# A change to a kernel

A Trainium2 kernel in Tile. Each change is traced through the code before it is run; then its result is given, and at the end why.

## The inputs

From the reference program:

~~~python
kernel_name = 'mk_conv_seq_d4_conv_nchw128_f8d26d'
~~~

The reference program's inputs, by name, type and shape:

~~~text
x: float32 [2, 128, 64, 64]
L0_conv_gn_w: float32 [128]
L0_conv_gn_b: float32 [128]
L0_conv_w_qkv: float32 [384, 128]
L0_conv_b_qkv: float32 [384]
L0_conv_w_proj: float32 [128, 128]
L0_conv_b_proj: float32 [128]
L1_conv_cv1_w: float32 [64, 128, 3, 3]
L1_conv_cv1_g: float32 [64]
L1_conv_cv1_b: float32 [64]
L1_conv_conv0_w: float32 [128, 64, 9, 9]
L1_conv_conv0_g: float32 [128]
L1_conv_conv0_b: float32 [128]
L1_conv_offx_w: float32 [18, 64, 3, 3]
L1_conv_offx_b: float32 [18]
L1_conv_offx_g: float32 [18]
L1_conv_offx_beta: float32 [18]
L1_conv_dscx_w: float32 [128, 64, 9]
L1_conv_dscx_b: float32 [128]
L1_conv_gnx_g: float32 [128]
L1_conv_gnx_b: float32 [128]
L1_conv_offy_w: float32 [18, 64, 3, 3]
L1_conv_offy_b: float32 [18]
L1_conv_offy_g: float32 [18]
L1_conv_offy_beta: float32 [18]
L1_conv_dscy_w: float32 [128, 64, 9]
L1_conv_dscy_b: float32 [128]
L1_conv_gny_g: float32 [128]
L1_conv_gny_b: float32 [128]
L1_conv_fuse_w: float32 [128, 384, 1, 1]
L1_conv_fuse_g: float32 [128]
L1_conv_fuse_b: float32 [128]
L2_conv_w1: float32 [128, 128, 3, 3]
L2_conv_b1: float32 [128]
L2_conv_w2: float32 [128, 128, 3, 3]
L2_conv_b2: float32 [128]
L3_conv_ln_w: float32 [128]
L3_conv_ln_b: float32 [128]
L3_conv_W_in: float32 [512, 128]
L3_conv_conv_w: float32 [256, 1, 4]
L3_conv_conv_b: float32 [256]
L3_conv_W_xp: float32 [40, 256]
L3_conv_W_dt: float32 [256, 8]
L3_conv_b_dt: float32 [256]
L3_conv_A_log: float32 [256, 16]
L3_conv_Dp: float32 [256]
L3_conv_W_out: float32 [128, 256]
L3_conv_W_fuse: float32 [128, 512]
L3_conv_b_fuse: float32 [128]
~~~

## The kernel

This version passes the check below. Parts that the changes do not touch are left out, as marked.

~~~python
from contextlib import ExitStack
import numpy as np
import concourse.bass as bass
import concourse.tile as tile
from concourse import mybir
from concourse.masks import make_identity
from concourse._compat import with_exitstack
F32 = mybir.dt.float32
F16 = mybir.dt.float16
BF16 = mybir.dt.bfloat16
F32R = mybir.dt.float32r
I32 = mybir.dt.int32
# ... lines 13 to 16 left out
P = 128
NB = 2
HW = 64
L = HW * HW
BLK = 512
NBLK = L // BLK
RB = BLK // HW
NH = 4
CH = P // NH
K9 = 9
KC = K9 // 2
HP = HW + 2
H8 = HW + 2 * KC
N_STATE = 16
# ... lines 31 to 42 left out
def interior(g, b, r0=0, rows=HW):
    return g.xa[:, b, 1 + r0 : 1 + r0 + rows, 1 : 1 + HW]
def columns(g, b, w0, n):
    return g.xa[:, b, 1 : 1 + HW, 1 + w0 : 1 + w0 + n].rearrange("p h w -> p w h")
def img(t):
    return t.rearrange("p (r w) -> p r w", w=HW)
def vec(g, name):
    i = VI[name]
    return g.vecs[:, i : i + 1]
# ... lines 52 to 74 left out
def layer0(g, I):
    nc, tc = g.nc, g.tc
    with ExitStack() as ctx:
# ... lines 78 to 92 left out
        with ExitStack() as pctx:
            pw = pctx.enter_context(tc.tile_pool(name="l0pw", bufs=1))
# ... lines 95 to 115 left out
            def group_norm(b):
# ... lines 117 to 124 left out
                for k in range(NBLK):
                    xv = interior(g, b, k * RB, RB)
# ... lines 127 to 142 left out
            def values(b, k):
                pv = psg.tile([P, BLK], F32, name="pm")
                for r in range(RB):
                    half = slice(64 * (r % 2), 64 * (r % 2) + 64)
                    nc.tensor.matmul(
                        pv[half, r // 2 * P : (r // 2 + 1) * P], g.xa[:, b, 1 + k * RB + r, 1 : 1 + HW], wv,
# ... lines 149 to 151 left out
                nc.scalar.copy(v32.rearrange("p c h d -> p (c h d)"), pv)
                dst = v3[b][:, 4 * k : 4 * k + 4]
                nc.scalar.copy(dst[:, :, :, 0:CH], v32)
                nc.gpsimd.tensor_sub(v32, v32, dst[:, :, :, 0:CH])
                nc.scalar.copy(dst[:, :, :, CH : 2 * CH], v32)
                return lambda: nc.gpsimd.tensor_sub(dst[:, :, :, 2 * CH : 3 * CH], v32, dst[:, :, :, CH : 2 * CH])
            with tc.manual_schedule():
                for b in range(NB):
                    group_norm(b)
                due = []
                for b in range(NB):
                    for k in range(NBLK):
                        for j in range(2):
                            f = rotated(b, k, j)
                            for f0 in due:
                                f0()
                            due = [f]
                        due.append(values(b, k))
                    if b == 0:
                        load_head(g, qd, kd, q4, k4, 0)
                for f0 in due:
                    f0()
            t4 = pw.tile([P, NB, 2], F32, name="t4")
# ... lines 175 to 181 left out
            hn = pw.tile([1, NB, 2, NH], F32, name="hn")
            nc.vector.tensor_copy(hn.rearrange("p b j h -> p (b j h)"), pn[0:1, : NB * 2 * NH])
            pr = pw.tile([1, NB, NH], F32, name="pr")
            nc.vector.tensor_mul(pr, hn[:, :, 0, :], hn[:, :, 1, :])
            ok = pw.tile([1, NB, NH], F32, name="ok")
            nc.vector.tensor_scalar(ok, pr, 81.0, None, ALU.is_lt)
            okm = pw.tile([1, 1], F32, name="okm")
# ... lines 189 to 195 left out
def load_head(g, qd, kd, q4, k4, n):
    b, h = divmod(n, NH)
    rows = slice(h * CH, (h + 1) * CH)
    src = kd[b][rows, :].rearrange("p (j r m) -> p j r m", r=4, m=P)
    for r in range(4):
        g.nc.sync.dma_start(k4[n % 2][r * CH : (r + 1) * CH], src[:, :, r, :])
        g.nc.sync.dma_start(q4[n % 2][r * CH : (r + 1) * CH, :], qd[b][rows, :])
def attend(g, v3, wpt, bo, qd, kd, q4, k4):
    nc, tc = g.nc, g.tc
    NS = L // P
    GR = 2
    with ExitStack() as ctx:
# ... lines 208 to 213 left out
        def scores(group):
            ps = pss.tile([P, GR, BLK], F32, name="ps")
            for i, (b, h, qb, kb) in enumerate(group):
                rows = slice((kb % 4) * CH, (kb % 4 + 1) * CH)
                nc.tensor.matmul(
                    ps[:, i, :], k4[h % 2][rows, kb // 4, :], q4[h % 2][rows, qb * BLK : (qb + 1) * BLK],
# ... lines 220 to 226 left out
        def weigh(group, e):
            nonlocal acc
            for i, (b, h, qb, kb) in enumerate(group):
                if kb == 0:
                    acc = psa.tile([P, BLK], F32, name="acc")
                nc.tensor.matmul(acc, v3[b][:, kb, h, :], e[:, i, :], start=(kb == 0), stop=(kb == NS - 1))
                if kb == NS - 1:
                    normalise(b, h, qb, acc)
                    if h == NH - 1:
                        done.append((b, qb))
        def normalise(b, h, qb, acc):
# ... lines 238 to 244 left out
            for j in range(3):
                rows = slice(32 * j, 32 * j + 32)
                nc.vector.tensor_tensor(parts[:, j, :], acc[rows], rec[rows], ALU.mult)
# ... lines 248 to 251 left out
        def project(b, qb):
            pp = pss.tile([P, GR, BLK], F32, name="ps")
            nc.tensor.matmul(pp[:, 0, :], wpt, att[b][:, qb * BLK : (qb + 1) * BLK], start=True, stop=True)
            xv = interior(g, b, qb * RB, RB)
            nc.vector.scalar_tensor_tensor(xv, img(pp[:, 0, :]), bo, xv, ALU.add, ALU.add)
        units = [
            (b, h, qb, kb) for b in range(NB) for h in range(NH) for qb in range(NBLK) for kb in range(NS)
        ]
        held, done = [], []
        for u in range(0, len(units), 4):
            if done and u % NS == 4 * 7:
                project(*done.pop(0))
            for i in range(u, u + 4, GR):
                held.append((units[i : i + GR], scores(units[i : i + GR])))
            if len(held) > 8 // GR:
                for i in range(u, u + 4, GR):
                    weigh(*held.pop(0))
# ... lines 269 to 275 left out
def attend_any(g, v3, wp3, bo, qd, kd, q4):
    nc, tc = g.nc, g.tc
    NS = L // P
    with ExitStack() as ctx:
        big = ctx.enter_context(tc.tile_pool(name="l0big", bufs=1))
        sm = ctx.enter_context(tc.tile_pool(name="l0sm", bufs=2))
        at = ctx.enter_context(tc.tile_pool(name="l0at", bufs=2))
# ... lines 283 to 287 left out
        for b in range(NB):
# ... lines 289 to 291 left out
            def scores(qt, h):
                rows = slice(h * CH, (h + 1) * CH)
                s16 = at.tile([P, L], F16, name="s16")
                mx = sm.tile([P, 4], F32, name="mx")
                for j in range(4):
                    ps = pss.tile([P, 2, BLK], F32, name="ps")
                    for i in range(2):
                        k0 = (2 * j + i) * BLK
                        nc.tensor.matmul(
                            ps[:, i, :],
                            qr[rows, qt * P : (qt + 1) * P],
                            kr[rows, k0 : k0 + BLK],
# ... lines 304 to 306 left out
                    nc.vector.tensor_scalar(
                        s16[:, j * 2 * BLK : (j + 1) * 2 * BLK],
                        ps.rearrange("p a b -> p (a b)"),
                        1.0, None, ALU.mult, ALU.max, accum_out=mx[:, j : j + 1],
# ... lines 311 to 315 left out
                nc.vector.tensor_scalar(nm, nm16, 8.0, None, ALU.add)
                e16 = at.tile([P, L], F16, name="e16s")
                return s16, nm, e16
            for qt in range(NS):
                aT = sm.tile([96, NH, P], F32, name="aT")
                for h in range(NH):
                    s16, nm, e16 = scores(qt, h)
                    nc.scalar.activation(e16, s16, AF.Exp, bias=nm)
                    pt = at.tile([P, NS, P], F16, name="pt")
# ... lines 325 to 331 left out
                    for s in range(NS):
                        nc.tensor.matmul(po, v3[b][:, s, h, :], pt[:, s, :], start=(s == 0), stop=(s == NS - 1))
# ... lines 334 to 336 left out
                    nc.vector.tensor_tensor(aT[:, h, :], po[0:96], rec, ALU.mult)
# ... lines 338 to 340 left out
                xv = interior(g, b, qt * 2, 2)
                nc.vector.scalar_tensor_tensor(xv, img(pp), bo, xv, ALU.add, ALU.add)
# ... lines 343 to 364 left out
def stem_and_wide(g, I, hz, fw):
    nc, tc = g.nc, g.tc
    RP = 16
    NP = HW // 2
    NQ = K9 // 3
    CW = (H8 - 2) // 2
    with ExitStack() as ctx:
        a = ctx.enter_context(tc.tile_pool(name="l1a", bufs=1))
        wk = ctx.enter_context(tc.tile_pool(name="l1awk", bufs=2))
# ... lines 374 to 376 left out
        w0 = a.tile([P, K9, NQ, 3, P], F32, name="w0")
# ... lines 378 to 383 left out
        for b in range(NB):
            nc.sync.dma_start(g.xs[b].rearrange("c (h w) -> c h w", w=HW), interior(g, b))
        w1 = a.tile([P, K9, NQ, P], F32, name="w1")
# ... lines 387 to 390 left out
        def wide_weights(t0):
            g0, g1, g2 = (w0[:, t0 : t0 + 3, :, x, :] for x in range(3))
            u = w1[:, t0 : t0 + 3]
            nc.vector.tensor_add(u, g0, g2)
            nc.vector.tensor_add(u, u, g1)
            nc.vector.tensor_scalar(u, u, 0.5, None, ALU.mult)
            nc.vector.tensor_sub(g1, u, g1)
        def stem(k):
            r0 = k * RB
            pc = ps.tile([P, BLK], F32, name="m")
            for t in range(9):
                dy, dx = divmod(t, 3)
                for b in range(NB):
                    nc.tensor.matmul(
                        pc[64 * b : 64 * b + 64, :], cw[:, t, :],
                        g.xa[:, b, r0 + dy : r0 + dy + RB, dx : dx + HW],
                        start=(t == 0), stop=(t == 8),
                    )
            nc.scalar.activation(
                hz[:, KC + r0 : KC + r0 + RB, KC : KC + HW], img(pc), AF.Gelu,
                bias=vec(g, "cv1_b"), scale=vec(g, "cv1_g"),
            )
            rows = hz[:, KC + r0 : KC + r0 + RB, :]
            for p in range(2):
                d = [rows[:, :, p + x : p + x + 2 * CW - 1 : 2] for x in range(3)]
                o = [t[:, p, r0 : r0 + RB, :] for t in comb]
# ... lines 417 to 419 left out
        def product(m, x, b, k):
            half = slice(64 * b, 64 * b + 64)
            for dy in sorted(range(K9), key=lambda d: abs(d - KC)):
                i0, i1 = max(0, KC - dy - k * RP), min(RP, HW + KC - dy - k * RP)
                for q in range(NQ):
                    x0 = 3 * q + (x > 0)
                    r0 = k * RP + i0 + dy - KC
                    src = comb[(0, 1, 2, 0)[x]][half, x0 % 2, r0 : r0 + i1 - i0, x0 // 2 : x0 // 2 + NP]
                    w = w1[half, dy, q, :] if x == 1 else w0[half, dy, q, (0, 0, 1, 2)[x], :]
                    yield lambda m=m, w=w, src=src, i0=i0, i1=i1, f=(dy == KC and q == 0), l=(dy == 2 * KC and q == NQ - 1): (
                        nc.tensor.matmul(m[:, i0 * NP : i1 * NP], w, src, start=f, stop=l)
                    )
        def fuse(k, o):
            for b in range(NB):
                for h in range(2):
                    pf = ps.tile([P, BLK], F32, name="m")
                    nc.tensor.matmul(pf, fw[:, 0, :], flat(o[b][:, h * RB : (h + 1) * RB, :]), start=True, stop=True)
                    xv = interior(g, b, k * RP + h * RB, RB)
                    if h:
                        nc.scalar.copy(xv, img(pf))
                    else:
                        nc.vector.tensor_copy(xv, img(pf))
        with tc.manual_schedule():
# ... lines 443 to 447 left out
            for k in range(HW // RP):
                m, y, o = {}, {}, {}
                for n, x in enumerate((1, 2, 0, 3)):
# ... lines 451 to 455 left out
                    for b in range(NB):
                        if x == 1:
                            m1 = wk.tile([P, BLK], F32, name=f"m1{b}", bufs=1)
                            nc.scalar.copy(m1, m[1, b])
                            y[b] = [wk.tile([P, BLK], F32, name=f"y{i}{b}") for i in range(2)]
                            y[b].append(m1)
                        elif x == 2:
                            nc.vector.tensor_add(y[b][0], y[b][2], m[2, b])
                            nc.vector.tensor_sub(y[b][1], y[b][2], m[2, b])
                        else:
# ... lines 466 to 468 left out
                            if x == 0:
                                o[b] = wk.tile([P, RP, HW], F32, name=f"o{b}", bufs=1)
                            nc.scalar.activation(
                                o[b][:, :, i::2], y[b][i].rearrange("p (r i) -> p r i", i=NP), AF.Silu,
                                bias=vec(g, "conv0_b"), scale=vec(g, "conv0_g"),
# ... lines 474 to 477 left out
            fuse(HW // RP - 1, ready)
def offsets(g, I, hz, pos):
    nc, tc = g.nc, g.tc
    with ExitStack() as ctx:
# ... lines 482 to 495 left out
        nc.vector.scalar_tensor_tensor(ob, ov[:, 0:1], ov[:, 1:2], ov[:, 2:3], ALU.mult, ALU.add)
        yt = a.tile([64, L], F32, name="yt")
        def conv(k):
            pc = ps.tile([P, BLK], F32, name="pc")
            for t in range(9):
                dy, dx = divmod(t, 3)
                x0 = KC - 1 + dx
                for e in range(2):
                    y0 = (k + e) * RB + KC - 1 + dy
# ... lines 505 to 509 left out
        def place(k, pc):
            th = sm.tile([P, BLK], F32, name="th")
            nc.scalar.activation(th, pc, AF.Tanh, bias=ob, scale=ov[:, 0:1])
# ... lines 513 to 518 left out
            for e in range(2):
                r0 = (k + e) * RB
                for di in range(2):
                    out = img(yt[32 * di : 32 * di + 32])
                    if di == 0:
                        out = out.rearrange("p w h -> p h w")
                    src = img(y0[64 * e + 32 * di : 64 * e + 32 * di + 32])
                    eng = nc.gpsimd if e else nc.vector
                    eng.tensor_scalar(out[:, r0 : r0 + RB, :], src, 0.0, HW - 1.0, ALU.max, ALU.min)
# ... lines 528 to 537 left out
def snakes(g, ctx, hz, pos, dsc, dsw, grp, fw):
    nc, tc = g.nc, g.tc
    CN = 4
    NT = KC
# ... lines 542 to 547 left out
    wk = ctx.enter_context(tc.tile_pool(name="l1wk", bufs=4))
    psb = ctx.enter_context(tc.tile_pool(name="l1psb", bufs=2, space=PSUM))
# ... lines 550 to 569 left out
    def positions(di, m):
        if di > 1:
            return
        hats[di, m] = wk.tile([P, 2, NT, CN, HW], F32, name="hats")
        for b in range(NB):
            for x in range(2):
                o = (32 * di + 9 * b + FAR * x) * L + m * CN * HW
                src = pos.rearrange("r x -> (r x)")[o : o + NT * (L - HW)].rearrange("(t x) -> t x", x=L - HW)
                nc.sync.dma_start(
                    hats[di, m][64 * b : 64 * b + 64, x].rearrange("p t i h -> p t (i h)"),
                    src[:, : CN * HW].partition_broadcast(64),
                )
    def hat(di, m):
        if di < 2:
            v = hats[di, m].rearrange("p x t i h -> p (x t i h)")
            nc.scalar.activation(v, v, AF.Abs, bias=vec(g, "npixel"))
            nc.vector.tensor_scalar(v, v, 1.0, 0.0, ALU.subtract, ALU.min)
    def sample(di, m, i):
        pf = [psf.tile([P, 2, NT, HW], F32, name="pf") for b in range(NB)]
        parts = []
        for j in range(2):
# ... lines 591 to 595 left out
            parts.append((j, t0, t1))
# ... lines 597 to 605 left out
        for b in range(NB):
# ... lines 607 to 610 left out
            for dst, src in todo:
                if b:
                    nc.vector.tensor_copy(dst, src)
                else:
                    nc.scalar.copy(dst, src)
    def convolve(di, j, st):
        acc = [psa.tile([P, RB, HW], F32, name=f"acd{b}") for b in range(NB)]
        for b in range(NB):
            half = slice(64 * b, 64 * b + 64)
            u0 = KC + j * RB
            src = (
# ... lines 622 to 624 left out
            nc.tensor.matmul(acc[b], dsc[half, di, :], src, start=True, stop=False)
        for b in range(NB):
            jobs = []
            for t in range(NT):
                i = 0
                while i < RB:
                    slot = (j * RB + i + t) % RING
                    n = min(RB - i, RING - slot)
                    jobs.append((t, i, i + n, slot))
# ... lines 634 to 640 left out
            nc.scalar.activation(o, flat(acc[b]), AF.Identity, bias=vec(g, f"dsc{'xy'[di]}_b"))
            nc.vector.bn_stats(st[:, b, j, :], o)
    def affine(di, st):
# ... lines 644 to 646 left out
        gamma, beta = (vec(g, f"gn{'xy'[di]}_{v}").to_broadcast([P, NB]) for v in "gb")
# ... lines 648 to 656 left out
        nc.scalar.activation(rs, pg[:, NB : 2 * NB], AF.Sqrt, bias=g.eps5)
# ... lines 658 to 662 left out
    def share(di, b, j, c):
        v = {}
        def silu():
            v["o"] = om.tile([P, BLK], F32, name="osil2")
            src = oraw[:, b, j * BLK : (j + 1) * BLK]
            nc.scalar.activation(v["o"], src, AF.Silu, bias=c[1][:, b : b + 1], scale=c[0][:, b : b + 1])
            v["p"] = psb.tile([P, BLK], F32, name="pb")
            nc.tensor.matmul(v["p"], fw[:, 1 + di, :], v["o"], start=True, stop=True)
        def add():
            v["f"] = columns(g, b, j * RB, RB) if di == 0 else interior(g, b, j * RB, RB)
            nc.vector.tensor_add(v["f"], v["f"], img(v["p"]))
            if di == 1:
                nc.scalar.activation(v["f"], v["f"], AF.Silu, bias=vec(g, "fuse_b"), scale=vec(g, "fuse_g"))
# ... lines 676 to 680 left out
        return silu, add, stats
    def in_turn(blocks):
        turns = []
        for n in range(len(blocks) + 2):
            turns.append([blocks[n - k][k] for k in range(3) if 0 <= n - k < len(blocks)])
        return turns
    with tc.manual_schedule():
# ... lines 688 to 692 left out
        for n in range(2 * NCH):
# ... lines 694 to 704 left out
                st0 = st
            if n == NCH:
                c = affine(0, st0)
                later = in_turn([share(0, b, j, c) for j in range(NBLK) for b in range(NB)])
            for _ in range(3):
                if later:
                    for f in later.pop(0):
                        f()
        c = affine(1, st)
        later = in_turn([share(1, b, j, c) for b in range(NB) for j in range(NBLK)])
        for fs in later:
            for f in fs:
                f()
def gate_stats(g, sm, b, st):
    nc = g.nc
    mv = sm.tile([P, 2], F32, name="mv2")
    nc.vector.bn_aggr(mv, st.rearrange("p k s -> p (k s)"))
    nc.vector.tensor_scalar(g.stat[:, b, 0:1], mv[:, 0:1], -1.0, None, ALU.mult)
# ... lines 723 to 828 stand in the diff
    ND = 3
    NNG = N_STATE // NJ
    HB = 3
    with ExitStack() as ctx:
        a = ctx.enter_context(tc.tile_pool(name="l3a", bufs=1))
        dr = ctx.enter_context(tc.tile_pool(name="l3dr", bufs=2, space=bass.MemoryType.DRAM))
        psd = ctx.enter_context(tc.tile_pool(name="l3psd", bufs=3, space=PSUM))
        psb = ctx.enter_context(tc.tile_pool(name="l3psb", bufs=2, space=PSUM))
        psy = ctx.enter_context(tc.tile_pool(name="l3psy", bufs=1, space=PSUM))
        psm = ctx.enter_context(tc.tile_pool(name="l3psm", bufs=2, space=PSUM))
        winz = a.tile([P, 2, P], F32, name="winz")
        nc.sync.dma_start(winz, I["winzT"])
        wxp = a.tile([P, 2, 40], F32, name="wxp")
        nc.sync.dma_start(wxp, I["wxpT"])
        wdt = a.tile([40, 2, P], F32, name="wdt")
        nc.sync.dma_start(wdt[32:40], I["wdtT"])
        am = a.tile([P, 2, 4, NNG], F32, name="am")
        nc.sync.dma_start(am, I["alog4"])
# ... lines 847 to 850 left out
        with ExitStack() as sctx:
# ... lines 852 to 856 left out
            for hf in range(2):
                pw = psb.tile([P, BLK], F32, name="pbc")
                nc.tensor.matmul(pw, wout[:, hf, :], wfu.rearrange("p d o -> p (d o)"), start=True, stop=True)
                nc.vector.tensor_copy(mt[:, hf].rearrange("p d o -> p (d o)"), pw)
            winx = st.tile([P, 2, P], F32, name="winx")
            nc.sync.dma_start(winx, I["winX"])
            for hf in range(2):
                pw = psb.tile([P, BLK], F32, name="pbc")
                for s in range(4):
                    ws = st.tile([P, P], F32, name="ws", bufs=2)
                    nc.vector.tensor_scalar(ws, winx[:, hf, :], vec(g, f"cw{hf}_{3 - s}"), None, ALU.mult)
                    nc.tensor.transpose(pw[:, s * P : (s + 1) * P], ws, g.ident)
                nc.vector.tensor_copy(wcs[:, hf].rearrange("p s o -> p (s o)"), pw)
        d4 = ctx.enter_context(tc.tile_pool(name="l3d4", bufs=2))
        wk = ctx.enter_context(tc.tile_pool(name="l3wk", bufs=4))
        up = ctx.enter_context(tc.tile_pool(name="l3u", bufs=2))
        ck = ctx.enter_context(tc.tile_pool(name="l3ck", bufs=2))
# ... lines 874 to 880 left out
        nc.vector.tensor_scalar(less, g.ident[0:32, 0:32], -1.0, None, ALU.mult)
# ... lines 882 to 885 left out
        for hf in range(2):
            nc.vector.tensor_scalar(ddp[:, hf, :], g.ident, vec(g, f"dp_{hf}"), None, ALU.mult)
# ... lines 888 to 890 left out
        def ln_mean(b, k):
            N[k, "mean"] = psm.tile([P, BLK], F32, name="pm3")
            nc.tensor.matmul(N[k, "mean"], onesm, interior(g, b, k * RB, RB), start=True, stop=True)
        def ln_square(b, k):
            if b == 0:
                t = wk.tile([P, 4, BLK], F32, name="db")
# ... lines 897 to 901 left out
            nc.vector.tensor_sub(img(xc), interior(g, b, k * RB, RB), img(N[k, "mean"]))
# ... lines 903 to 906 left out
        def ln_scale(b, k):
            nc.scalar.activation(N[k, "sq"], N[k, "var"], AF.Ln, bias=g.eps5)
            nc.scalar.activation(N[k, "sq"], N[k, "sq"], AF.Exp, scale=-0.5)
            nc.gpsimd.tensor_mul(N[k, "xc"], N[k, "xc"], N[k, "sq"])
        def ln_store(b, k):
            xn = xns[b]
            nc.scalar.activation(
                flat(xn[:, HB + k * RB : HB + (k + 1) * RB, :]), N[k, "xc"], AF.Identity, bias=vec(g, "ln_b"), scale=vec(g, "ln_w")
# ... lines 915 to 934 left out
        def window(blk, shift):
            b, nd, c = blk
            xn = xns[b]
            if dirs[nd][1]:
                r0 = HB - shift
                return xn[:, r0 : r0 + HW, c * RB : (c + 1) * RB].rearrange("p h w -> p w h")
            f0 = HB * HW + c * BLK - shift
            return flat(xn)[:, f0 : f0 + BLK]
        def shaped(blk, t):
            return img(t) if dirs[blk[1]][1] else t
# ... lines 945 to 950 left out
        def conv_silu(i):
            u = S[i]["u"] = up.tile([P, 2, BLK], F32, name="u")
            for hf in range(2):
                nc.scalar.activation(u[:, hf, :], S[i].pop(("pu", hf)), AF.Silu, bias=vec(g, f"cb_{hf}"))
            nc.scalar.preload_act_table_set("natural_log_exp_and_others")
        def zproj(i):
            S[i]["pz"] = []
            for hf in range(2):
                pz = psm.tile([P, BLK], F32, name="pm3")
                nc.tensor.matmul(shaped(blocks[i], pz), winz[:, hf, :], window(blocks[i], 0), start=True, stop=True)
                S[i]["pz"].append(pz)
        def zproj_silu(i):
            z = S[i]["z"] = up.tile([P, 2, BLK], F32, name="z")
            for hf, pz in enumerate(S[i].pop("pz")):
# ... lines 965 to 970 left out
        def xproj_copy(i):
            px = S[i].pop("px")
            S[i]["xd"] = ck.tile([40, BLK], F32, name="xd", bufs=1)
            nc.scalar.copy(S[i]["xd"], px[:40, :])
            bc = S[i]["bc"] = ck.tile([4 * N_STATE, BLK], F32R, name="bc")
            nc.scalar.copy(bc[0:32], px[0:32, :])
# ... lines 977 to 984 left out
        def rest_copy(i):
            nc.scalar.copy(S[i]["bc"][32:64], S[i].pop("pl")[0:32, :])
# ... lines 987 to 989 left out
        def softplus(i, hf):
            pdt = S[i].pop(("pdt", hf))
            dd = S[i]["dd", hf] = ck.tile([P, 2, BLK], F32, name="dd")
            nc.scalar.activation(dd[:, 1, :], pdt, AF.Abs, bias=vec(g, f"bdt_{hf}"))
            nc.scalar.activation(dd[:, 0, :], pdt, AF.Relu, bias=vec(g, f"bdt_{hf}"))
            nc.scalar.activation(dd[:, 1, :], dd[:, 1, :], AF.Exp, scale=-1.0)
            nc.scalar.activation(dd[:, 1, :], dd[:, 1, :], AF.Ln, bias=g.one)
# ... lines 997 to 1001 left out
        def spread_store(i, hf):
            S[i]["dx", hf] = dr.tile([P, 2, BLK], F32, name="dx")
            nc.sync.dma_start(S[i]["dx", hf], S[i].pop(("dd", hf)))
        def spread_load(i, hf):
            s_ = S[i]
            dx = s_.pop(("dx", hf))
            dd4 = d4.tile([P, 2, 4, BLK], F32, name="dd4")
            for x in range(2):
                src = dx[:, x, :].rearrange("(q c) t -> c q t", c=32)
                for j in range(NJ):
                    nc.sync.dma_start(dd4[32 * j : 32 * j + 32, x], src)
            s_["d4", hf] = dd4
        def weights(k):
# ... lines 1015 to 1018 left out
        def copies(i, x, ng):
            t = S[i][x, ng] = ck.tile([P, BLK], F32, name=f"{x}4_{ng}", bufs=1)
            r0 = NJ * ng + (N_STATE if x == "c" else 0)
            for j in range(NJ):
                nc.sync.dma_start(t[32 * j : 32 * j + 32], S[i]["bx"][r0 + j].partition_broadcast(32))
        def db_dve(k):
            i, hf, ng = groups[k]
            x, n = G[k], ND
            x["db"] = wk.tile([P, 4, BLK], F32, name="db")
            nc.vector.tensor_tensor(
                x["db"][:, :n, :], x.pop("pb").unsqueeze(1).to_broadcast([P, n, BLK]), S[i]["d4", hf][:, 1, :n, :], ALU.mult
            )
        def db_pool(k):
            i, hf, ng = groups[k]
            x, n = G[k], ND
            nc.gpsimd.tensor_tensor(
                x["db"][:, n:, :], S[i]["b", ng].unsqueeze(1).to_broadcast([P, 4 - n, BLK]), S[i]["d4", hf][:, 1, n:, :], ALU.mult
            )
        def expo(k, q):
            i, hf, ng = groups[k]
            da = psd.tile([P, BLK], F32, name="da")
            nc.scalar.activation(da, S[i]["d4", hf][:, 0, q, :], AF.Exp, scale=am[:, hf, q, ng : ng + 1])
            G[k]["da", q] = da
        def scan(k, q):
            i, hf, ng = groups[k]
            d0, d1 = G[k].pop(("da", q)), G[k]["db"][:, q, :]
            if dirs[blocks[i][1]][2]:
                d0, d1 = d0[:, ::-1], d1[:, ::-1]
            first = i % NBLK == 0
            nc.vector.tensor_tensor_scan(d1, d0, d1, 0.0 if first else hl[:, hf, ng, q, :], ALU.mult, ALU.add)
        def keep(k, h):
# ... lines 1050 to 1052 left out
            nc.scalar.copy(hl[:, hf, ng, qs], G[k]["db"][:, qs, last : last + 1])
# ... lines 1054 to 1068 left out
        def gate(i, hf):
            s_ = S[i]
            gt = s_["gt", hf] = ck.tile([P, BLK], F32, name="gt")
            nc.vector.tensor_tensor(gt, s_.pop(("y", hf)), s_["z"][:, hf, :], ALU.mult)
        def project(i):
# ... lines 1074 to 1076 left out
            s_["xv"] = columns(g, b, c * RB, RB) if dirs[nd][1] else interior(g, b, c * RB, RB)
            nc.tensor.matmul(img(pf), g.ident, s_["xv"], start=True, stop=False)
            for hf in range(2):
                nc.tensor.matmul(pf, mt[:, hf, dirs[nd][0], :], s_["gt", hf], start=False, stop=(hf == 1))
        def finish(i):
            b, nd, c = blocks[i]
            s_ = S.pop(i)
            if nd == 0:
                nc.scalar.activation(s_["xv"], img(s_["pf"]), AF.Identity, bias=vec(g, "b_fuse"))
            elif nd < 3:
                nc.scalar.copy(s_["xv"], img(s_["pf"]))
            else:
                res = ck.tile([P, BLK], F32, name="sq", bufs=1)
                nc.scalar.copy(res, s_["pf"])
# ... lines 1091 to 1101 left out
        def front_act(i, slot):
            if i < NBK:
                if slot == 0:
                    conv_silu(i)
                elif slot == 1:
                    xproj_copy(i)
                elif slot == 2:
                    softplus(i, 0)
                elif slot == 3:
                    softplus(i, 1)
                elif slot == 4:
                    rest_copy(i)
                elif slot == 5:
                    zproj_silu(i)
        def transfers(i, slot):
            if i < NBK:
                if slot == 2:
                    bc_store(i)
                elif slot == 4:
                    spread_store(i, 0)
                elif slot == 5:
# ... lines 1123 to 1130 left out
        def front_pe(i, slot):
            if i < NBK:
                if slot == 1:
                    xproj(i)
                elif slot == 2:
                    delta(i, 0)
                elif slot == 3:
                    delta(i, 1)
                elif slot == 4:
                    xproj_rest(i)
                elif slot == 5:
                    zproj(i)
            if i + 1 < NBK:
                if slot == 6:
                    begin(i + 1)
                elif slot == 7:
# ... lines 1147 to 1158 left out
        with tc.manual_schedule():
            tc.keep_in_program_order(nc.scalar.preload_act_table_set("natural_log_exp_and_others"))
            nc.scalar.activation(am, am, AF.Exp)
            nc.vector.tensor_scalar(am, am, -1.0, None, ALU.mult)
# ... lines 1163 to 1179 left out
            weights(0)
            weights(1)
# ... lines 1182 to 1187 left out
            for k in range(len(groups) + 6):
# ... lines 1189 to 1193 left out
                if k + 2 < len(groups):
                    weights(k + 2)
                for q in range(4):
# ... lines 1197 to 1202 left out
                    for j, hf in (((k - 5) // 8, 0), ((k - 9) // 8, 1)):
                        if q == 3 and 8 * j + 5 + 4 * hf == k and 0 <= j < NBK:
                            gate(j, hf)
# ... lines 1206 to 1215 left out
                if i >= 1 and i <= NBK:
                    if slot == 3:
                        project(i - 1)
                    elif slot == 4:
# ... lines 1220 to 1227 left out
def body(ctx, tc, I, out, layers=(0, 1, 2, 3), dump=None):
# ... lines 1229 to 1231 left out
    keep = ctx.enter_context(tc.tile_pool(name="keep", bufs=1))
    g.xa = keep.tile([P, NB, HP, HP], F32, name="xa")
    for b in range(NB):
        for k in range(4):
            src = I["x"][b, :, k * 2 * BLK : (k + 1) * 2 * BLK]
            nc.sync.dma_start(interior(g, b, k * 2 * RB, 2 * RB), src.rearrange("c (h w) -> c h w", w=HW))
    for e in (0, HP - 1):
        nc.gpsimd.memset(g.xa[:, :, e, :], 0.0)
        nc.gpsimd.memset(g.xa[:, :, 1 : HP - 1, e], 0.0)
    g.vecs = keep.tile([P, len(VEC)], F32, name="vecs")
    nc.scalar.dma_start(g.vecs, I["vecs"])
    g.ident = keep.tile([P, P], F32, name="ident")
    make_identity(nc, g.ident)
    cst = keep.tile([P, 4], F32, name="cst")
    for i, v in enumerate((1e-6, 1e-5, 1.0, 0.5)):
        nc.vector.memset(cst[:, i : i + 1], v)
    g.eps6, g.eps5, g.one, g.half = (cst[:, i : i + 1] for i in range(4))
    if 0 in layers:
# ... lines 1250 to 1256 stand in the diff
        g.gates = 1 in layers
        if 1 in layers:
            layer1(g, I)
        if 2 in layers:
            layer2(g, I)
        elif 1 in layers:
# ... lines 1263 to 1269 stand in the diff
        for b in range(NB):
            nc.sync.dma_start(out[b].rearrange("c (h w) -> c h w", w=HW), interior(g, b))
def _constants():
    dh = P // 2
    inv_freq = 1.0 / 10000.0 ** (np.arange(0, dh, 2, dtype=np.float32) / dh)
    f = np.arange(HW, dtype=np.float32)[:, None] * inv_freq[None, :]
    fh = np.broadcast_to(f[:, None, :], (HW, HW, P // 4))
    fw = np.broadcast_to(f[None, :, :], (HW, HW, P // 4))
    freqs = np.concatenate([fh, fw], axis=-1).reshape(L, dh)
    scale = 1.0 / np.sqrt(np.sqrt(CH))
    sign = np.tile(np.array([-1.0, 1.0], np.float32), P // 2)[:, None]
    cossin = scale * np.stack(
        [np.repeat(np.cos(freqs), 2, axis=1).T, sign * np.repeat(np.sin(freqs), 2, axis=1).T], axis=1
    )
    hsel = np.kron(np.eye(NH, dtype=np.float32), np.ones((CH, 1), np.float32))
    grp_mod = np.kron(np.full((P // 4, P // 4), 4.0 / P, np.float32), np.eye(4, dtype=np.float32))
    grp_div = np.kron(np.eye(P // 4, dtype=np.float32), np.full((4, 4), 0.25, np.float32))
    one = np.zeros((K9, K9), np.float32)
# ... lines 1288 to 1301 left out
def _arrays(i):
# ... lines 1303 to 1308 left out
    swap = lambda v: v.reshape(P // 2, 2, *v.shape[1:])[:, ::-1].reshape(v.shape)
    wq, wk, bq, bk = l0["w_qkv"][:P], l0["w_qkv"][P : 2 * P], l0["b_qkv"][:P], l0["b_qkv"][P : 2 * P]
    cols = {
# ... lines 1312 to 1314 left out
        "b1": l2["b1"], "b2": l2["b2"], "ln_w": l3["ln_w"], "ln_b": l3["ln_b"], "b_fuse": l3["b_fuse"],
# ... lines 1316 to 1323 left out
    taps = lambda w: w.transpose(1, 2, 3, 0).reshape(w.shape[1], -1, w.shape[0])
# ... lines 1325 to 1334 left out
    a = {
        "x": i["x"].reshape(NB, P, L),
        "vecs": np.stack([cols[n] for n in VEC], axis=1),
        "wqkT": np.stack([wq.T, swap(wq).T, wk.T, swap(wk).T], axis=1), "wvT": l0["w_qkv"][2 * P :].T,
        "wprojT": l0["w_proj"].T, "wproj3": np.concatenate([l0["w_proj"].reshape(P, NH, CH).transpose(2, 1, 0)] * 3), "bv": l0["b_qkv"][2 * P :],
# ... lines 1340 to 1342 left out
        "w1T": taps(l2["w1"]), "w2T": taps(l2["w2"]),
# ... lines 1344 to 1353 left out
def kernel(**inputs):
# ... lines 1355 to 1358 left out
    for name, a in _arrays(inputs).items():
        arrays[f"in_{name}"] = a
        aps[name] = nc.dram_tensor(f"in_{name}", a.shape, mybir.dt.from_np(a.dtype), kind="ExternalInput").ap()
# ... lines 1362 to 1366 left out
~~~

## The check

Each version is built for the chip and then run in the instruction-level simulator with its race detector on. The run must end, and the outputs must be finite and agree with the reference within bounds. A version can fail by a data race, a semaphore race, a deadlock, NaN or inf, wrong values, a read of memory that it has not written, or a refusal by the build. The simulator fills memory that was never written with NaN and refuses most reads of bytes that still belong to an earlier tile. Tile gives a tile its slot at its first write; tiles of one tag take their slots in the order in which the code first writes them, while other ready work may be reordered; a deadlock over slots is found when the kernel is built. The race detector takes semaphore waits and drains, with what follows from them, as order. Queue order serves between TensorE's matmuls and transposes, except in the row-tile case below; on another engine it does not order a compute instruction's write after an earlier compute instruction's read, whatever the distance. It also counts as data races, when nothing orders them, two engines on one PSUM bank and 32-partition quadrant, reads included; two matmuls from different row tiles of one tiling mode into one bank and quadrant; and two Pool instructions in which different Q7 cores both read or both write the same 16 partitions, the cores being counted from each operand's start partition. A wait on an engine's compute instruction covers its earlier compute instructions. Most reads of SBUF or PSUM bytes last written under another tensor's name are refused, padding included.

## Change 1, to the kernel above

~~~diff
--- before.py
+++ after.py
@@ -723,106 +723,169 @@
     den = sm.tile([P, 1], F32, name="den")
     nc.vector.tensor_scalar(den, mv[:, 1:2], 4.0 * L / (L - 1.0), 4.0e-4, ALU.mult, ALU.add)
     nc.vector.reciprocal(g.stat[:, b, 1:2], den)
-def gate(g, b, r0, rows, e, xr, eng):
+def gate(g, b, r0, rows, e, xr, dst, view, eng):
     nc = g.nc
     nc.sync.dma_start(xr, g.xs[b][:, r0 * HW : (r0 + rows) * HW])
     fu = interior(g, b, r0, rows)
     nc.scalar.activation(img(e), fu, AF.Square, bias=g.stat[:, b, 0:1])
     nc.scalar.activation(e, e, AF.Sigmoid, bias=g.half, scale=g.stat[:, b, 1:2])
     nc.vector.tensor_mul(img(e), img(e), fu)
-    eng.tensor_add(fu, img(xr), img(e))
-def pair_weights(g, I, pool, stage):
+    eng.tensor_add(dst, view(xr), view(e))
+def quad_weights(g, u, raw, scale):
     nc = g.nc
-    g.pw = []
-    for n, scale in ((1, 1.0), (2, 1.0 / 3.0)):
-        raw = stage.tile([P, 3, 3, P], F32, name=f"raw{n}")
-        nc.scalar.dma_start(raw.rearrange("p y x o -> p (y x) o"), I[f"w{n}T"])
-        u = pool.tile([P, 3, 4, P], F32, name=f"u{n}")
-        nc.vector.tensor_add(u[:, :, 3, :], raw[:, :, 0, :], raw[:, :, 2, :])
-        nc.vector.tensor_add(u[:, :, 1, :], u[:, :, 3, :], raw[:, :, 1, :])
-        nc.vector.tensor_sub(u[:, :, 2, :], u[:, :, 3, :], raw[:, :, 1, :])
-        nc.vector.tensor_scalar(u[:, :, 1:3, :], u[:, :, 1:3, :], 0.5 * scale, None, ALU.mult)
-        for x in (0, 2):
-            nc.vector.tensor_scalar(u[:, :, x + x // 2, :], raw[:, :, x, :], scale, None, ALU.mult)
-        g.pw.append(u)
+    g0, g1, g2 = (raw[:, :, x, :] for x in range(3))
+    nc.vector.tensor_add(u[:, :, 0, :], g0, g2)
+    nc.vector.tensor_add(u[:, :, 1, :], u[:, :, 0, :], g1)
+    nc.vector.tensor_sub(u[:, :, 2, :], u[:, :, 0, :], g1)
+    nc.vector.tensor_scalar(u[:, :, 1:3, :], u[:, :, 1:3, :], -scale / 6.0, None, ALU.mult)
+    nc.vector.scalar_tensor_tensor(u[:, :, 0, :], g2, 4.0, g0, ALU.mult, ALU.add)
+    nc.vector.scalar_tensor_tensor(u[:, :, 3, :], g1, 2.0, u[:, :, 0, :], ALU.mult, ALU.add)
+    nc.vector.scalar_tensor_tensor(u[:, :, 4, :], g1, -2.0, u[:, :, 0, :], ALU.mult, ALU.add)
+    nc.vector.tensor_scalar(u[:, :, 3:5, :], u[:, :, 3:5, :], scale / 24.0, None, ALU.mult)
+    nc.vector.tensor_scalar(u[:, :, 0, :], g0, 0.25 * scale, None, ALU.mult)
+    nc.vector.tensor_scalar(u[:, :, 5, :], g2, scale, None, ALU.mult)
 def layer2(g, I):
     nc, tc = g.nc, g.tc
-    RP = 16
-    NP = HW // 2
+    RP = 32
+    NQ = HW // 4
+    NS = NQ + 1
+    NK = HW // RP
+    NX = 6
     with ExitStack() as ctx:
         a = ctx.enter_context(tc.tile_pool(name="l2a", bufs=1))
-        wk = ctx.enter_context(tc.tile_pool(name="l2wk", bufs=2))
+        wk = ctx.enter_context(tc.tile_pool(name="l2wk", bufs=1))
         ps = ctx.enter_context(tc.tile_pool(name="l2ps", bufs=8, space=PSUM))
         b23 = a.tile([P, 1], F32, name="b23")
         nc.vector.tensor_scalar(b23, vec(g, "b2"), 1.0 / 3.0, None, ALU.mult)
-        v = [[a.tile([P, 4, HP, NP], F32, name=f"v{j}{b}") for b in range(NB)] for j in range(2)]
-        for j in range(2):
-            for b in range(NB):
-                for e in (0, HP - 1):
-                    nc.gpsimd.memset(v[j][b][:, :, e, :], 0.0)
-        mid = [a.tile([P, RP, HP], F32, name=f"mid{i}") for i in range(2)]
-        for t in mid:
-            for e in (0, HP - 1):
-                nc.gpsimd.memset(t[:, :, e], 0.0)
-        def combine(dst, k, src):
-            o = dst[:, :, 1 + k * RP : 1 + (k + 1) * RP, :]
-            d = [src[:, :, i : i + 2 * NP - 1 : 2] for i in range(4)]
-            nc.vector.tensor_add(o[:, 1], d[1], d[2])
-            nc.vector.tensor_sub(o[:, 2], d[2], d[1])
-            nc.gpsimd.tensor_sub(o[:, 0], d[0], d[2])
-            nc.gpsimd.tensor_sub(o[:, 3], d[1], d[3])
+        v = [[a.tile([P, NX, HP, NQ], F32, name=f"v{j}{b}") for b in range(NB)] for j in range(2)]
+        mid = [a.tile([P, 4, RP, NS], F32, name=f"mid{i}") for i in range(2)]
+        raw = mid[1].rearrange("p c r i -> p (c r i)")[:, : 9 * P]
+        nc.sync.dma_start(raw, I["w2T"].rearrange("p t o -> p (t o)"))
+        u2 = a.tile([P, 3, NX, P], F32, name="u2")
+        weights = (g.u1, u2)
+        first = [
+            v[1][b].rearrange("p x r i -> p (x r i)")[:, : 4 * HW * NS].rearrange("p (c r i) -> p c r i", r=HW, i=NS)
+            for b in range(NB)
+        ]
+        image = [
+            g.xa[:, b].rearrange("p r w -> p (r w)")[:, : 4 * HW * NS].rearrange("p (c r i) -> p c r i", r=HW, i=NS)
+            for b in range(NB)
+        ]
+        def inner(t):
+            return t[:, :, :, 0:NQ]
+        def by_column(t):
+            return t.rearrange("p (r i c) -> p c r i", i=NQ, c=4)
+        def rows_of(t):
+            return t.rearrange("p (r i) -> p r i", i=NQ)
+        def columns_of(src, r0, n):
+            flat_src = src.rearrange("p c r i -> p (c r i)")
+            base = (3 * src.shape[2] + r0) * NS - 1
+            d = [flat_src[:, base : base + n * NS].rearrange("p (r i) -> p r i", i=NS)[:, :, 0:NQ]]
+            d += [src[:, c, r0 : r0 + n, 0:NQ] for c in range(4)]
+            return d + [src[:, 0, r0 : r0 + n, 1:NS]]
+        def differences(src, r0, n):
+            d = columns_of(src, r0, n)
+            t = [rows_of(wk.tile([P, BLK], F32, name=f"g{i}"))[:, :n, :] for i in range(2)]
+            nc.gpsimd.tensor_sub(t[0], d[0], d[2])
+            nc.gpsimd.tensor_sub(t[1], d[5], d[3])
+            return t
+        def combine(dst, at, src, r0, n, t):
+            d = columns_of(src, r0, n)
+            o = [dst[:, x, 1 + at : 1 + at + n, :] for x in range(NX)]
+            d42, d31, h = (rows_of(wk.tile([P, BLK], F32, name=f"t{i}"))[:, :n, :] for i in range(3))
+            stt = nc.vector.scalar_tensor_tensor
+            stt(o[2], d[2], -4.0, d[4], ALU.mult, ALU.add)
+            stt(h, d[1], -4.0, d[3], ALU.mult, ALU.add)
+            nc.vector.tensor_add(o[1], o[2], h)
+            nc.vector.tensor_sub(o[2], o[2], h)
+            nc.vector.tensor_sub(d42, d[4], d[2])
+            nc.vector.tensor_sub(d31, d[3], d[1])
+            stt(o[3], d31, 2.0, d42, ALU.mult, ALU.add)
+            stt(o[4], d31, -2.0, d42, ALU.mult, ALU.add)
+            stt(o[0], t[0], 4.0, d42, ALU.mult, ALU.add)
+            stt(o[5], d31, -4.0, t[1], ALU.mult, ALU.add)
         def gated(b, k):
+            r0, r1 = (0, 17, 33, 49, 64)[k : k + 2]
+            n = r1 - r0
+            dst = first[b][:, :, r0:r1, 0:NQ]
             if g.gates:
-                t = v[1][1][:, k, 1:65, :].rearrange("p r i -> p (r i)")
-                gate(g, b, k * RP, RP, t[:, :1024], t[:, 1024:], nc.gpsimd if b else nc.vector)
-        def image_rows(b, k):
-            return g.xa[:, b, 1 + k * RP : 1 + (k + 1) * RP, :]
+                t = wk.tile([P, 2, 17 * HW], F32, name="gt")
+                gate(g, b, r0, n, t[:, 0, : n * HW], t[:, 1, : n * HW], dst, by_column, nc.gpsimd if b else nc.vector)
+            else:
+                nc.vector.tensor_copy(dst, interior(g, b, r0, n).rearrange("p r (i c) -> p c r i", c=4))
+            combine(v[0][b], r0, first[b], r0, n, differences(first[b], r0, n))
+        def settle(b):
+            nc.scalar.copy(image[b], first[b])
         def block(step, j, b, k):
             m = {}
-            for x in (1, 2, 0, 3):
+            for x in (1, 2, 3, 4, 0, 5):
                 m[x] = ps.tile([P, BLK], F32, name="m")
                 for dy in range(3):
                     r0 = k * RP + dy
                     nc.tensor.matmul(
-                        m[x], g.pw[j][:, dy, x, :], v[j][b][:, x, r0 : r0 + RP, :].rearrange("p r i -> p (r i)"),
+                        m[x], weights[j][:, dy, x, :], v[j][b][:, x, r0 : r0 + RP, :].rearrange("p r i -> p (r i)"),
                         start=(dy == 0), stop=(dy == 2),
                     )
-            m1 = wk.tile([P, BLK], F32, name="m1")
-            nc.scalar.activation(m1, m[1], AF.Identity, bias=vec(g, "b1") if j == 0 else b23)
-            y = [wk.tile([P, BLK], F32, name=f"y{i}") for i in range(2)]
-            nc.vector.tensor_add(y[0], m1, m[2])
-            nc.vector.tensor_sub(y[1], m1, m[2])
-            nc.vector.tensor_add(y[0], y[0], m[0])
-            nc.vector.tensor_sub(y[1], y[1], m[3])
-            pairs = [t.rearrange("p (r i) -> p r i", i=NP) for t in y]
+            s, p = (wk.tile([P, BLK], F32, name=f"m{i}", bufs=2) for i in range(2))
+            d, q = (wk.tile([P, BLK], F32, name=f"t{i}") for i in (3, 4))
+            nc.scalar.activation(s, m[1], AF.Identity, bias=vec(g, "b1") if j == 0 else b23)
+            nc.scalar.copy(p, m[3])
+            nc.vector.tensor_sub(d, s, m[2])
+            nc.vector.tensor_add(s, s, m[2])
+            nc.vector.tensor_sub(q, p, m[4])
+            nc.vector.tensor_add(p, p, m[4])
+            t = mid[k % 2]
+            y = [t[:, c, :, 0:NQ] for c in range(4)]
+            stt = nc.vector.scalar_tensor_tensor
+            stt(y[1], rows_of(q), 2.0, rows_of(d), ALU.mult, ALU.add)
+            stt(y[2], rows_of(p), 4.0, rows_of(s), ALU.mult, ALU.add)
+            stt(d, q, 8.0, d, ALU.mult, ALU.add)
+            nc.vector.tensor_add(s, s, p)
+            nc.vector.tensor_add(y[0], rows_of(s), rows_of(m[0]))
+            nc.vector.tensor_add(y[3], rows_of(d), rows_of(m[5]))
+            xv = image[b][:, :, k * RP : (k + 1) * RP, 0:NQ]
             if j == 0:
-                t = mid[k % 2]
-                for i in range(2):
-                    nc.scalar.activation(t[:, :, 1 + i : 1 + i + 2 * NP - 1 : 2], pairs[i], AF.Relu)
-                combine(v[1][b], k, t)
+                nc.scalar.activation(inner(t), inner(t), AF.Relu)
+                where = (v[1][b], k * RP, t, 0, RP)
+            elif step < 2:
+                nc.vector.tensor_add(xv, xv, inner(t))
+                where = (v[0][b], k * RP, image[b], k * RP, RP)
             else:
-                rows = image_rows(b, k)
-                for i in range(2):
-                    xv = rows[:, :, 1 + i : 1 + i + 2 * NP - 1 : 2]
-                    nc.gpsimd.tensor_add(xv, xv, pairs[i])
-                if step < 2:
-                    combine(v[0][b], k, rows)
-                else:
-                    xv = rows[:, :, 1 : 1 + HW]
-                    nc.scalar.activation(xv, xv, AF.Relu)
-        NK = HW // RP
+                nc.vector.tensor_add(inner(t), inner(t), xv)
+                if k == NK - 1:
+                    for n in range(NK):
+                        out = interior(g, b, n * RP, RP).rearrange("p r (i c) -> p c r i", c=4)
+                        nc.scalar.activation(out, inner(mid[n]), AF.Relu)
+                where = None
+            if due:
+                combine(*due.pop())
+            if where:
+                due.append((*where, differences(*where[2:])))
+        due = []
         with tc.manual_schedule():
-            for k in range(NK):
+            for b in range(NB):
+                nc.gpsimd.memset(first[b][:, :, :, NQ:], 0.0)
+                for e in (0, HP - 1):
+                    nc.gpsimd.memset(v[0][b][:, :, e, :], 0.0)
+            nc.gpsimd.memset(mid[0][:, :, :, NQ:], 0.0)
+            for k in range(4):
                 gated(0, k)
-                combine(v[0][0], k, image_rows(0, k))
+            settle(0)
+            quad_weights(g, u2, raw.rearrange("p (y x o) -> p y x o", y=3, x=3), 1.0 / 3.0)
+            nc.gpsimd.memset(mid[1][:, :, :, NQ:], 0.0)
             for step in range(3):
                 for j in range(2):
                     for b in range(NB):
+                        if step == 0 and j == 0:
+                            for e in (0, HP - 1):
+                                nc.gpsimd.memset(v[1][b][:, :, e, :], 0.0)
                         for k in range(NK):
                             block(step, j, b, k)
                             if step == j == b == 0:
-                                gated(1, k)
-                                combine(v[0][1], k, image_rows(1, k))
+                                gated(1, 2 * k)
+                                gated(1, 2 * k + 1)
+                        if step == j == b == 0:
+                            settle(1)
 def layer3(g, I, out):
     nc, tc = g.nc, g.tc
     NJ = 4
@@ -1250,7 +1313,10 @@
         layer0(g, I)
     with tc.tile_pool(name="l2w", bufs=1) as pool:
         with tc.tile_pool(name="l2stage", bufs=1) as stage:
-            pair_weights(g, I, pool, stage)
+            raw = stage.tile([P, 9, P], F32, name="raw")
+            nc.scalar.dma_start(raw, I["w1T"])
+            g.u1 = pool.tile([P, 3, 6, P], F32, name="u1")
+            quad_weights(g, g.u1, raw.rearrange("p (y x) o -> p y x o", x=3), 1.0)
         dr = ctx.enter_context(tc.tile_pool(name="dr", bufs=1, space=bass.MemoryType.DRAM))
         g.xs = [dr.tile([P, L], F32, name=f"xs{b}") for b in range(NB)]
         g.stat = pool.tile([P, NB, 2], F32, name="stat")
@@ -1263,7 +1329,7 @@
             with tc.tile_pool(name="l1g", bufs=1) as gp:
                 t = gp.tile([P, 2, L], F32, name="t")
                 for b in range(NB):
-                    gate(g, b, 0, HW, t[:, 0], t[:, 1], nc.vector)
+                    gate(g, b, 0, HW, t[:, 0], t[:, 1], interior(g, b), img, nc.vector)
     if 3 in layers:
         layer3(g, I, out)
     else:
~~~

### Trace

1. The diff, hunk by hunk.
- `gate`: new arguments `dst`, `view`; the last add goes to `dst`.
- `quad_weights` replaces `pair_weights`: six weight planes from three taps.
- `layer2` sizes: `RP = 32`, `NQ = 16`, `NS = 17`, `NK = 2`; pool `l2wk` now has `bufs=1`; `v` is [P,6,66,16]; `mid` is [P,4,32,17].
- Views: `first[b]` over `v[1][b]`, `image[b]` over `g.xa`, `raw` over `mid[1]`.
- `columns_of`, `differences` (tags `g0`, `g1`), `combine` (tags `t0`, `t1`, `t2`), `gated` (tag `gt`), `settle`.
- `block`: six PSUM tiles `m`, SBUF tags `m0`, `m1` (two slots), `t3`, `t4`, and a list `due` that holds one combine back.
- Main loop: new memsets, `gated(1, 2 * k)` and `gated(1, 2 * k + 1)` between blocks.
- `body`: `g.u1` staged; the other `gate` call passes `interior(g, b), img`.

2. Space. The large items per partition: `xa` 34,848; `u1` 9,216; four `v` tiles at 25,344 make 101,376; `mid` 17,408; `u2` 9,216; `gt` 8,704; seven single 2 KiB tags (`g0`, `g1`, `t0` to `t4`) 14,336; `m0`, `m1` doubled 8,192. That is 203,296 bytes, plus about 1 KiB of constants. The Trainium skill's SBUF page gives about 208 KiB usable, 212,992 bytes, so some 8 KiB remain.

3. Views. Does any view run past its tile? `first` needs 4·64·17 = 4,352 of 6,336 elements; `image` needs 4,352 of 4,356; `raw` needs 1,152 of 2,176. All lie inside. Does later code need the halo of `xa` that `image` overwrites? The printed lines of `layer3` and the output DMA use `interior` and `columns` only; the halo users `stem` and the layer 1 code come earlier. Left-out lines of `layer3` cannot be checked.

4. Padding. `base = (3 * src.shape[2] + r0) * NS - 1` with r0 = 0 on `first` is element 3,263, which is plane 2, row 63, column 16. `nc.gpsimd.memset(first[b][:, :, :, NQ:], 0.0)` wrote it under the same tile. With r0 = 17 it is plane 3, row 16, column 16, also zeroed. `d[5]` reads columns 1 to 16, the last being the zero pad. `image` gets its pads through `settle`; `mid[0]` and `mid[1]` have theirs memset, the second after `quad_weights` has read `raw`. No unwritten byte is read.

5. Algebra. Taking `t[0]` = d0−d2, `o[0]` = 4(d0−d2)+(d4−d2) = 4d0−5d2+d4, with weight g0/4. `o[5]` = −4(d3−d1)+d5−d3 = 4d1−5d3+d5, with weight g2. Planes 1 and 2 carry −1/6, planes 3 and 4 carry (g0+4g2±2g1)/24. Outputs: `y[0]` = s+p+m0, `y[1]` = d+2q, `y[2]` = s+4p, `y[3]` = d+8q+m5. This matches the four-output, three-tap transform. The bias sits in `m[1]` only, which enters `s` and `d` once each. It closes.

6. Slots of the `first` phase. `gated(0, k)` for k = 0..3 calls `combine(..., differences(...))` directly: `g0`, `g1` are written, then read within the same call. Each later `g0` waits for a read that stands earlier in the code. With one slot this works.

7. Slots in steady state. In `block`, `combine(*due.pop())` comes before `due.append((*where, differences(*where[2:])))`. So the old `g0`, `g1` are read before new ones are allocated. For consecutive blocks that order holds: step 0, j = 1, b = 0, k = 0 pops the entry of j = 0, b = 1, k = 1, then allocates. `mid[1]` is likewise read before block k = 1 rewrites it.

8. Is there a place where a `g0` is allocated while `due` still holds one? The loop reads:
`block(step, j, b, k)`
`if step == j == b == 0:`
`gated(1, 2 * k)`
Trip step = j = b = k = 0: `due` is empty, so nothing is popped. `where = (v[1][b], k * RP, t, 0, RP)` is set, and `differences(mid[0], 0, 32)` writes tiles A of tags `g0` and `g1`. They are kept in `due`, unread.

9. Next comes `gated(1, 0)`. Its last line calls `differences(first[1], 0, 17)`, which allocates tiles B of the same names `g0`, `g1` in the same `wk`, where no `bufs` override stands and the pool has one slot. The write of B(`g0`) needs A(`g0`) released. A's reader is `stt(o[0], t[0], 4.0, d42, ALU.mult, ALU.add)` in the held combine, popped only in `block(0, 0, 0, 1)`, after `gated(1, 0)` and `gated(1, 1)` in the code.

10. Could reordering carry the held combine ahead of B? That combine writes `d42` into a tile of tag `t0`, also one slot. Tiles of one tag are first written in code order, so the `t0` of `gated(1, 0)`'s combine takes its slot first. Its release depends on that combine's own `stt(o[0], t[0], 4.0, d42, ...)`, which reads B(`g0`). The chain: B(`g0`) waits for A's reader; A's reader needs the held combine's `t0`; that `t0` waits for the gated combine's `o[0]`; that `o[0]` needs B(`g0`). The cycle closes under any order, and program order on VectorE closes it even sooner.

11. Does another path release A? `due` has one pop site, inside `block`, and no block lies between the append and `gated(1, 0)`. Nothing else reads or drops A. Both values of `g.gates` reach the same last line of `gated`, so the cycle does not depend on that flag.

12. Remaining places. PSUM: six `m` tiles per block against eight slots, each read within the block, so they recycle. The `m0`, `m1`, `t3`, `t4` tiles all live inside one block. GpSimd's new operands are SBUF only. VectorE's PSUM reads take one PSUM input each, as in `stt`-free adds such as `nc.vector.tensor_add(s, s, m[2])`. Patterns such as `xv` have three free dimensions within the instruction's tensor layout.

13. Weighing. Values, pads, space and PSUM close. The single-slot `g0`/`g1` tags, held across `gated(1, 0)` by `due`, form a cycle on every schedule, met while the kernel is built and before any value is computed. The forecast is a deadlock over slots.

Verdict before the run: it deadlocks (chance of passing: 4 in 100).

### Result

The version deadlocked.

~~~text
DeadlockException: Deadlock detected!
Tile g0_39339 (needed by I-39341, InstTensorTensor from kernel.py::789) is waiting for a slot of tag 'g0' (without tag= or offset=, a tile's tag is its name) of pool 'l2wk' (bufs=1); all of that tag's slots are held by g0_39329.
Tile gt_39437 (needed by I-39438, InstDMACopy from kernel.py::728) is waiting for a slot of tag 'gt' (without tag= or offset=, a tile's tag is its name) of pool 'l2wk' (bufs=1); all of that tag's slots are held by gt_39356.
If the tiles on a line above must be live at the same time, raise bufs= for their tag or give some of them another tag.
  line 1429, in kernel: with tile.TileContext(nc) as tc:
~~~

## Trying a fix

Steps 8 to 10 found this. `g0_39329` is the tile held in `due`, `g0_39339` the one `gated(1, 0)` needs in `l2wk` (bufs=1). The `gt_39437` wait follows: `gated(1, 1)` needs the slot of `gt_39356`. The held combine must precede `gated`.

~~~diff
--- before.py
+++ after.py
@@ -883,4 +883,6 @@
                             block(step, j, b, k)
                             if step == j == b == 0:
+                                while due:
+                                    combine(*due.pop())
                                 gated(1, 2 * k)
                                 gated(1, 2 * k + 1)
~~~

Both readers of the held `g0` and `g1` now stand before the next tiles of those tags, and `t0` to `t2` follow the same order. The flushed combine writes `v[1][0]`, whose `first[0]` view was settled earlier, and the next block finds `due` empty. No bytes are added to the 203,296 counted. Every other block still holds its combine back. The remaining risk is a fault in left-out lines or in values that the deadlock hid. Chance of passing: 86 in 100.

The patched version passed the check.

The run confirms that emptying `due` before `gated(1, 2 * k)` cures the fault for the check; the patched version was not run on a chip. It gives up the hold after the two blocks of step 0, `j = 0`, `b = 0`. "`gated(1, 1)` needs the slot" is wrong: `gt_39356` belongs to `gated(1, 1)`; `gated(1, 2)` waits. "must precede" is too strong: a second slot for `g0` and `g1`, untested, also breaks the cycle. "Every other block" omits `where = None` in step 2, `j = 1`.

## Why change 1 failed

The rule comes from the check's text: tiles of one tag are first written in code order, so with one slot the reader of a tile must be able to run before the next tile of that tag is written. Before the change `combine` took no tiles and nothing was held in a list: each call read its source and finished where it stood.

On a chip. The build stops while the instructions are being ordered, so no program exists and nothing reaches a chip.

The trace in hindsight. The forecast was right, by the real cause. Steps 8 to 10 decided it, and they hold: the entry left in `due`, the one-slot `g0` asked for by `gated(1, 0)`, and `t0` closing the cycle.

Step 3 rested in part on left-out lines of `layer3`, as it said. The trace did not name the `gt` wait that the message adds.

The deadlock alone left values and pads untested. The patched version passed with the buffers, views and arithmetic of the change as they were, so the check bears these out for that version.

To carry over. When a change holds a tile back in a list for a later call, look for every other call that allocates the same tag between the append and the pop, and compare with the tag's `bufs`.
